# A change to a kernel

A Trainium2 kernel in raw Bass. Each change is traced through the code before it is run; then its result is given, and at the end why.

## The inputs

From the reference program:

~~~python
kernel_name = 'mk_seq_preln_d1_jaxref_r4_537309'
_drawn_inputs = setup_inputs
def setup_inputs(seed: int=0):
    np.random.seed(seed)
    _w = jnp.asarray
    def _L0_attn_setup():
        import jax, jax.numpy as jnp
        import numpy as np
        B, T, E, H = (2, 512, 256, 16)
        D = E // H
        key = jax.random.key(seed)
        k = jax.random.split(key, 6)
        return {'x': jax.random.normal(k[0], (B, T, E), dtype=jnp.float32), 'w_att_val': jax.random.normal(k[1], (H, D, D), dtype=jnp.float32) * (6.0 / D) ** 0.5, 'wv_w': jax.random.normal(k[2], (E, E), dtype=jnp.float32) * E ** (-0.5), 'wv_b': jnp.zeros((E,), dtype=jnp.float32), 'out_w': jax.random.normal(k[3], (E, E), dtype=jnp.float32) * E ** (-0.5), 'out_b': jnp.zeros((E,), dtype=jnp.float32)}
    _L0_attn_in = _L0_attn_setup()
    def _L0_ffn_setup():
        import jax, jax.numpy as jnp
        import numpy as np
        BLOCK = 16
        _GRID = jnp.array([0.0, 0.5, 1.0, 1.5, 2.0, 3.0, 4.0, 6.0], dtype=jnp.float32)
        _MID = jnp.array([0.25, 0.75, 1.25, 1.75, 2.5, 3.5, 5.0], dtype=jnp.float32)
        def fp4_quant_dequant(x):
            shape = x.shape
            xb = x.reshape(shape[:-1] + (shape[-1] // BLOCK, BLOCK))
            scale = jnp.max(jnp.abs(xb), axis=-1, keepdims=True) / 6.0
            scale = jnp.maximum(scale, jnp.float32(1e-12))
            xn = xb / scale
            idx = jnp.searchsorted(_MID, jnp.abs(xn))
            q = _GRID[idx] * jnp.sign(xn) * scale
            return q.reshape(shape)
        def fp4_linear(x, w):
            xq = fp4_quant_dequant(x)
            wq = fp4_quant_dequant(w)
            return jnp.einsum('bsk,nk->bsn', xq, wq)
        key = jax.random.key(seed)
        k1, k2, k3, k4 = jax.random.split(key, 4)
        H, I = (256, 704)
        x = jax.random.normal(k1, (4, 1024, H), dtype=jnp.float32)
        w_gate = jax.random.normal(k2, (I, H), dtype=jnp.float32) * 0.02
        w_up = jax.random.normal(k3, (I, H), dtype=jnp.float32) * 0.02
        w_down = jax.random.normal(k4, (H, I), dtype=jnp.float32) * 0.02
        return {'x': x, 'w_gate': w_gate, 'w_up': w_up, 'w_down': w_down}
    _L0_ffn_in = _L0_ffn_setup()
    _d = {'L0_attn_x': _L0_attn_in['x'], 'L0_attn_w_att_val': _L0_attn_in['w_att_val'], 'L0_attn_wv_w': _L0_attn_in['wv_w'], 'L0_attn_wv_b': _L0_attn_in['wv_b'], 'L0_attn_out_w': _L0_attn_in['out_w'], 'L0_attn_out_b': _L0_attn_in['out_b'], 'L0_ffn_w_gate': _L0_ffn_in['w_gate'], 'L0_ffn_w_up': _L0_ffn_in['w_up'], 'L0_ffn_w_down': _L0_ffn_in['w_down']}
    _x0 = _d['L0_attn_x']
    _d['L0_attn_x'] = jax.random.normal(jax.random.fold_in(jax.random.key(seed), 1), (16, 512, 256), dtype=_x0.dtype)
    del _x0
    return _d
def setup_inputs(seed=0):
    import zlib
    import numpy as np
    out = dict(_drawn_inputs(seed))
    spreads = {'L0_attn_wv_b': (0.0, 0.1), 'L0_attn_out_b': (0.0, 0.1)}
    factors = {}
    for name, (base, spread) in spreads.items():
        noise = np.random.default_rng([zlib.crc32(name.encode()), seed]).standard_normal(out[name].shape)
        drawn = base * np.exp(spread * noise) if base else spread * noise
        out[name] = jnp.asarray(drawn.astype(out[name].dtype))
    for name, factor in factors.items():
        out[name] = (out[name] * factor).astype(out[name].dtype)
    return out
~~~

## The kernel

This version passes the check below. Parts that the changes do not touch are left out, as marked.

~~~python
import concourse.bass as bass
from concourse import mybir
from contextlib import ExitStack
F32 = mybir.dt.float32
F32R = mybir.dt.float32r
ALU = mybir.AluOpType
ACT = mybir.ActivationFunctionType
AX = mybir.AxisListType
P = 128
B, T, E = 16, 512, 256
H, D = 16, 16
I = 704
TT = T // P
TILES = B * TT
HALVES = E // P
# ... lines 16 to 18 left out
PAIRS = 2
# ... lines 20 to 24 left out
SLABS = 2 * I // P * HALVES + HALVES * ((I + P - 1) // P)
UNIT = 3
UNITS = B - 2
# ... lines 28 to 38 left out
    return dve.tensor_scalar(xn_row.rearrange("p (a d h) -> p a d h", d=D, h=HH),
                             x_row.rearrange("p o (a h d) -> p (o a) d h", d=D, h=HH),
                             mean, rstd, ALU.subtract, ALU.mult)
def wait(eng, semaphore, count):
    if not (isinstance(count, int) and count <= 0):
        eng.wait_ge(semaphore, count)
def rounds(eng, body, first, loop, last, unroll=2):
    for n in range(first, unroll * loop[0]):
        body(n, n % 2)
    with eng.Fori(*loop) as b:
        for u in range(unroll):
            body(unroll * b + u, u % 2)
    for n in range(unroll * loop[1], last):
        body(n, n % 2)
def build(nc, x, w_att, wv_w, wv_b, out_w, out_b, w_gate, w_up, w_down, out):
    def dram(name, shape, dt):
        return nc.dram_tensor(name, shape, dt, kind="Internal").ap()
    x_rows = dram("x_rows", [B, HALVES, 4, D, HH, T], F32)
    q_rows = dram("q_rows", [B, HALVES, 2, D, HH, T], F32)
    max_rows = dram("max_rows", [B * QUADS, 2 * QUAD * TT, TT, 32], F32)
    slabs = dram("slabs", [UNITS * UNIT + 4, P, P], F32)
    slabs_kept = dram("slabs_kept", [UNITS * UNIT, P, P], F32)
    whole = ExitStack()
    with whole:
        def sb(name, shape, dt=F32, ctx=whole):
            return ctx.enter_context(nc.sbuf_tensor(name, shape, dt))
        x_all = sb("x_all", [P, TILES, E])
        ident = sb("ident", [P, P])
        xn = sb("xn", [P, TT, E])
        splits = sb("splits", [P, 4, HALVES, T], F32R)
        out_T = sb("out_T", [P, HALVES, E])
        out_bias = sb("out_bias", [P, E])
        minus_half = sb("minus_half", [P, TT])
        eps = sb("eps", [P, TT])
        v_dense = sb("v_dense", [P, TT, E])
        stats = sb("stats", [P, TT, 6])
        mean_var = sb("mean_var", [P, TT, 2])
        rstd = sb("rstd", [P, TT])
        sems = {n: whole.enter_context(nc.semaphore(n)) for n in
                ("bn_done", "mv_done", "rstd_base", "rstd_done", "xn_done", "xh_done", "qh_done",
                 "stored0", "stored1", *(f"stack_loaded{g}" for g in range(QUADS)))}
        with ExitStack() as prep:
# ... lines 81 to 92 left out
            with ExitStack() as ctx:
                attention_block(nc, ctx, x, max_rows, w_gate, w_up, w_down, slabs, slabs_kept, **tiles)
        with ExitStack() as ctx:
            ffn_block(nc, ctx, x_all, ident, minus_half, eps, *ffn_weights(xn, splits), out)
def ffn_weights(xn, splits):
    flat = splits[:, :, :, :].rearrange("p k a t -> p (k a t)").bitcast(F32)
    n = HALVES * 2 * I
    full = I // P
    down = [flat[:, n + k * E:n + (k + 1) * E] for k in range(full)] + [xn[:, k, :] for k in range(len(FK) - full)]
# ... lines 102 to 104 left out
def load_stacks(sp, b, g, x_stack, q_stack, x_rows, q_rows, stored, stack_loaded):
    a, h0 = g * QUAD // HH, g * QUAD % HH
    sp.wait_ge(stored[a], STORES * (b + 1))
    for m in range(ROWS):
        h = h0 + PAIRS * m
        src = x_rows[bass.ds(b, 1), a, :, :, h:h + PAIRS, :]
        sp.dma_start(row_tile(x_stack[g], m).bitcast(F32),
                     src.rearrange("o k d h t -> (o k d) h t")).then_inc(stack_loaded[g], 16)
        src = q_rows[bass.ds(b, 1), a, :, :, h:h + PAIRS, :]
        for k in range(2):
            sp.dma_start(row_tile(q_stack[g], m)[2 * D * k:2 * D * k + 2 * D, :, :].bitcast(F32),
                         src.rearrange("o k d h t -> (o k d) h t")).then_inc(stack_loaded[g], 16)
def first_block(nc, ctx, x, w_att, wv_w, wv_b, out_w, out_b,
# ... lines 118 to 135 left out
    bn_done, mv_done, rstd_base, rstd_done, xn_done, xh_done, qh_done = (
        sems[n] for n in ("bn_done", "mv_done", "rstd_base", "rstd_done", "xn_done", "xh_done",
# ... lines 138 to 147 left out
    TURNS = [([vw_dh[:, n, a * P:(a + 1) * P] for a in range(HALVES) for n in range(HALVES)],
# ... lines 149 to 151 left out
    with nc.Block() as block:
        @block.sync
        def _(sp):
            def load_x(at, n, loaded):
                sp.dma_start(x_all[:, at * TT:(at + n) * TT, :],
                             x[at:at + n].rearrange("b (s p) e -> p (b s) e", p=P)).then_inc(loaded, 16)
            def store(a, dst, rows):
                for k, t in enumerate(rows):
                    sp.dma_start(dst[0:1, a, k].rearrange("o d h t -> (o d h) t"), t[:, a, :].bitcast(F32))\
                      .then_inc(stored[a], 16)
            load_x(0, 1, x_first)
            sp.dma_start(vw[:, :, :], wv_w.rearrange("(n p) e -> p n e", p=P)).then_inc(vw_loaded, 16)
            sp.dma_start(v_bias[:, :], wv_b.partition_broadcast(P)).then_inc(bias_loaded, 16)
            load_x(1, 1, x_second)
            sp.dma_start(ow[:, :, :], out_w.rearrange("(n p) e -> p n e", p=P)).then_inc(ow_loaded, 16)
            sp.dma_start(out_bias[:, :], out_b.partition_broadcast(P)).then_inc(bias_loaded, 16)
            for a in range(HALVES):
                sp.wait_ge(xl_done, a + 1)
                store(a, x_rows, (xh, xl, xl, xh))
            for a in range(HALVES):
                sp.wait_ge(ql_done, a + 1)
                store(a, q_rows, (qh, ql))
            sp.wait_ge(bias_loaded, 32)
            for g in range(2):
                load_stacks(sp, 0, g, x_stack, q_stack, x_rows, q_rows, stored, stack_loaded)
# ... lines 177 to 197 left out
        def _(act):
            def move(n):
                src, dst, _ = TURNS[n]
                act.wait_ge(turned, n + 1)
                rows = dst.shape[0]
                bank = turn_bank[n % 2][0:rows, 0:len(src), :]
                if len(dst.shape) == 2:
                    bank = bank.rearrange("p n t -> p (n t)")
                elif dst.shape[1] != len(src):
# ... lines 207 to 217 left out
            for a in range(HALVES):
                act.wait_ge(q_made, a + 1)
                act.activation(qh[:, a, :], q_bank[a][:, :], ACT.Copy, scale=D ** -0.5).then_inc(qh_done, 1)
            move(1)
        @block.tensor
        def _(pe):
            def turn(n):
                src, dst, before = TURNS[n]
                pe.wait_ge(*before)
                for k, t in enumerate(src):
# ... lines 228 to 249 left out
        def _(dve):
            def statistics(d):
                wait(dve, mv_done, TT * d)
                for s in range(TT):
                    dve.bn_stats(stats[:, s, :], x_all[:, d * TT + s:d * TT + s + 1, :]).then_inc(bn_done, 1)
            def aggregate(d):
                dve.wait_ge(bn_done, TT * (d + 1))
# ... lines 257 to 277 left out
            statistics(0)
# ... lines 279 to 287 left out
            statistics(1)
# ... lines 289 to 297 left out
def attention_block(nc, ctx, x, max_rows, w_gate, w_up, w_down, slabs, slabs_kept,
# ... lines 299 to 323 left out
    w_raw, w_units, w_level, w_turned = (sb(n, [P, UNIT * P]) for n in ("w_raw", "w_units", "w_level", "w_turned"))
    w_scale, w_inverse = (sb(n, [P, UNIT * P // BLK]) for n in ("w_scale", "w_inverse"))
    tie_down = sb("tie_down", [P, 1])
    scores = [pb(f"scores{k}", [P, T]) for k in range(QUAD)]
    ring = [pb(f"ring{k}", [P, T]) for k in range(4)]
    stack_loaded = [sems[f"stack_loaded{g}"] for g in range(QUADS)]
    max_loaded = [sem(f"max_loaded{g}") for g in range(QUADS)]
    bn_done, mv_done, rstd_base, rstd_done, xn_done, xh_done, qh_done = (
        sems[n] for n in ("bn_done", "mv_done", "rstd_base", "rstd_done", "xn_done", "xh_done",
# ... lines 333 to 337 left out
    x_low, q_low, x_centred = sem("x_low"), sem("q_low"), sem("x_centred")
    bias_added, max_stored = sem("bias_added"), sem("max_stored")
    m_ready, m_used, m_split, m_low, m_turned = (
        sem(n) for n in ("m_ready", "m_used", "m_split", "m_low", "m_turned"))
    s_ready, p_ready, pv_done, pv_begun, pv_ended, pv_summed = (
        sem(n) for n in ("s_ready", "p_ready", "pv_done", "pv_begun", "pv_ended", "pv_summed"))
    misc_ready, kept_used, sum_used, recip_done = (
        sem(n) for n in ("misc_ready", "kept_used", "sum_used", "recip_done"))
    w_copied, w_loaded, w_stored = sem("w_copied"), sem("w_loaded"), sem("w_stored")
    w_peak, w_scaled, w_inverted, w_tied, w_in_units, w_magnified, w_shifted, w_unshifted, w_quantized = (
        sem(n) for n in ("w_peak", "w_scaled", "w_inverted", "w_tied", "w_in_units", "w_magnified",
                         "w_shifted", "w_unshifted", "w_quantized"))
    LAST = B * QUADS - 1
    IN_STEP = {(0, 1): ("x0", "rows3"), (0, 3): ("q0", "x1", "turn0"), (1, 1): ("weights", "rows0"), (1, 3): ("v0", "turn1"),
               (2, 1): ("q1", "rows1"), (2, 3): ("proj0",), (3, 1): ("v1",), (3, 3): ("proj1", "rows2")}
    ALL = [kind for kinds in IN_STEP.values() for kind in kinds]
    PREPARE = ("x0", "q0", "x1", "q1", "v0", "v1")
# ... lines 355 to 369 stand in the diff
    def stands(kind, b):
        if not isinstance(b, int):
            return True
        if b < 0 or b > B:
            return False
        return {0: kind not in FINISH and kind != "weights", B - 1: kind not in PREPARE and kind != "weights",
                B: kind in FINISH}.get(b, True)
    def use(kind, b, kinds=ALL):
        order = [k for k in kinds if stands(k, b)]
        if isinstance(b, int):
            before = sum(stands(k, n) for n in range(b) for k in kinds)
        else:
            before = len(kinds) * b - sum(not stands(k, 0) for k in kinds)
        return before + order.index(kind)
    def uses_before(b, kinds):
        if isinstance(b, int):
            return sum(stands(k, n) for n in range(b) for k in kinds)
        return len(kinds) * b - sum(not stands(k, 0) for k in kinds)
    def in_ring(tile, b):
# ... lines 389 to 395 left out
        if kind == "max":
            return 0 <= QUADS * b + g + 2 < B * QUADS and (b >= 0 or g >= 2)
        return 0 <= QUADS * b + g + n - 1 < B * QUADS and (b < B or n == 0)
# ... lines 399 to 405 left out
    def room(tiles, b):
        counts, sample = {}, {}
        for tile in tiles:
            n, c, probe = AT[tile], b, b if isinstance(b, int) else 2
            while True:
                n -= len(ring)
                if n < 0:
                    n, c, probe = n + len(TILES_IN_RING), c - 1, probe - 1
                if isinstance(b, int) and c < -1:
                    break
                if in_ring(TILES_IN_RING[n], c):
                    semaphore, count = emptied(TILES_IN_RING[n], c)
                    size = emptied(TILES_IN_RING[n], probe)[1]
                    if semaphore not in counts or size > sample[semaphore]:
                        counts[semaphore], sample[semaphore] = count, size
                    break
        return list(counts.items())
    def prepared(c):
# ... lines 424 to 437 stand in the diff
    def head_of(place):
        return 2 * (place % ROWS) + place // ROWS
    with nc.Block() as block:
        @block.gpsimd
        def _(pool):
            def fill(n, at, value):
                wait(pool, pool_set, n)
                pool.memset(at, value).then_inc(pool_set, 1)
                return n + 1
            def set_up():
                n = 0
                for u in range(2):
                    n = fill(n, max_stack[u][:, :, :].bitcast(F32), 0.0)
                n = fill(n, one[:, :], 1.0)
                n = fill(n, tie_down[:, :], TIE_DOWN)
                n = fill(n, max_ones[:, :, :].bitcast(F32), 0.0)
                for m in range(ROWS):
                    n = fill(n, max_ones[KM * m:KM * m + 2, :, :].bitcast(F32), 1.0)
                for k in range(QUADS):
                    n = fill(n, v[k][:, :, :, D:VW], 0.0)
# ... lines 458 to 460 left out
            def deviation(d):
# ... lines 462 to 476 left out
            def ready_values(b, g, first):
# ... lines 478 to 483 left out
                at = x_all[:, bass.ds(i, 1), :].rearrange("p o e -> p (o e)")
                pool.tensor_tensor(at, at, out_bias[:, :], ALU.add).then_inc(bias_added, 1)
# ... lines 486 to 492 left out
            def split(kind, b):
                a = int(kind[1])
                at, high, low, high_done, low_done = (
# ... lines 496 to 499 left out
                pool.tensor_tensor(high[:, a, :], at[:, :], one[:, :].broadcast_to([P, T]), ALU.mult).then_inc(high_done, 1)
                pool.wait_ge(high_done, HALVES * (b + 1) + a + 1)
                pool.tensor_tensor(low[:, a, :], at[:, :], high[:, a, :].bitcast(F32), ALU.subtract)\
                    .then_inc(low_done, 1)
            def normalize(d, s):
                if s == 0:
                    pool.wait_ge(rstd_done, d + 1)
                    pool.wait_ge(misc_ready, use("x1", d - 2) + 1)
# ... lines 508 to 516 left out
            def weights(task, b):
                if task == "tie":
                    pool.wait_ge(w_peak, b + 1)
                    pool.tensor_tensor(w_raw[:, :], w_raw[:, :], tie_down[:, :].broadcast_to([P, UNIT * P]), ALU.mult).then_inc(w_tied, 1)
                elif task == "units":
# ... lines 522 to 529 left out
            def batch(b):
                first = isinstance(b, int) and b == 0
                last = isinstance(b, int) and b == B - 1
                for g in range(QUADS):
                    for j in range(TT):
                        for task in POOL_STEP.get((g, j), ()):
                            if task == "maxima":
                                if not (last and g == 3):
                                    split_maxima(QUADS * b + g + 1, (g + 1) % QUADS, first and g == 0)
                            elif task[:6] == "values":
                                ready_values(b, int(task[6]), first)
                            elif task == "halves":
                                if not (first and g == 0):
                                    add_halves(QUADS * b + g - 1, (g - 1) % QUADS)
                            elif task in ("tie", "units", "quantized"):
                                if quantizing(b):
                                    weights(task, b)
                            elif task == "deviation":
                                if prepared(b + 2):
                                    deviation(b + 2)
                            elif task[:6] == "normal":
                                if prepared(b + 2):
                                    normalize(b + 2, int(task[6]))
                            elif prepared(b + 1):
                                split(task, b)
            pool.memset(w_turned[:, :], 0.0).then_inc(w_stored, 16)
# ... lines 556 to 563 stand in the diff
        @block.sync
        def _(sp):
            def store(c, a, dst, name, rows):
                sp.wait_ge(x_low if name[0] == "x" else q_low, HALVES * (c - 1) + a + 1)
                for k, t in enumerate(rows):
                    sp.dma_start(dst[bass.ds(c, 1), a, k].rearrange("o d h t -> (o d h) t"),
                                 t[:, a, :].bitcast(F32)).then_inc(stored[a], 16)
            def store_half(c, a):
                store(c, a, x_rows, f"x{a}", (xh, xl, xl, xh))
                store(c, a, q_rows, f"q{a}", (qh, ql))
            def batch(b):
                last = isinstance(b, int) and b == B - 1
                for g in range(QUADS):
                    i = QUADS * b + g
                    if not last:
                        if g % 2 == 0:
                            store_half(b + 1, g // 2)
                        sp.wait_ge(s_ready, QUAD * TT * (i + 1))
                        load_stacks(sp, b + 1, g, x_stack, q_stack, x_rows, q_rows, stored, stack_loaded)
                        if g == 3 and quantizing(b + 1):
                            sp.wait_ge(w_quantized, b + 1)
                            load_weights(b + 1)
                        if g == 1 and stands("weights", b):
                            store_weights(b)
            def load_weights(b):
                sp.dma_start(w_raw[:, :].rearrange("p (s c) -> p s c", c=P),
                             slabs[bass.ds(UNIT * b, UNIT)].rearrange("s p c -> p s c")).then_inc(w_loaded, 16)
            def store_weights(b):
                sp.wait_ge(kept_used, use("weights", b, BY_ACT) + 1)
                sp.dma_start(slabs_kept[bass.ds(UNIT * (b - 1), UNIT)].rearrange("s p c -> p s c"),
                             w_turned[:, :].rearrange("p (s c) -> p s c", c=P)).then_inc(w_stored, 16)
            for g in range(2, QUADS):
                load_stacks(sp, 0, g, x_stack, q_stack, x_rows, q_rows, stored, stack_loaded)
# ... lines 597 to 604 stand in the diff
            sp.wait_ge(w_stored, 16 * (1 + UNITS))
            sp.wait_ge(w_loaded, 16 * (UNITS + 1))
            gate_up_kept = slabs_kept[0:2 * I // P * HALVES].rearrange("(r a) p c -> a p r c", a=HALVES)
            for a in range(HALVES):
                sp.dma_start(gate_up_T[:, a, :].rearrange("p (r c) -> p r c", c=P), gate_up_kept[a])\
                  .then_inc(ffn_loaded, 16)
            down_kept = slabs_kept[2 * I // P * HALVES:SLABS].rearrange("(n k) p c -> k p n c", n=HALVES)
            for k, (_, width) in enumerate(FK):
                sp.dma_start(down_T[k][0:width, :].rearrange("p (n c) -> p n c", c=P), down_kept[k, 0:width])\
                  .then_inc(ffn_loaded, 16)
            batch(B - 1)
            sp.wait_ge(ffn_loaded, 16 * (HALVES + len(FK)))
        @block.tensor
        def _(pe):
            def max_scores(b, g, n):
                c, q = b + (g + 2) // QUADS, (g + 2) % QUADS
                p, s = divmod(n, TT)
                tiles = [("max", g, ROWS * n + m) for m in range(ROWS)]
                if n == 0:
                    pe.wait_ge(stack_loaded[q], STACK * (c + 1))
                for semaphore, count in room(tiles, b):
                    pe.wait_ge(semaphore, count)
# ... lines 627 to 653 left out
            def prepare(kind, c):
# ... lines 655 to 662 left out
                else:
                    pe.wait_ge(kept_used, use("x1", c - 1, BY_ACT) + 1)
# ... lines 665 to 693 left out
            def turn_weights(b):
                out = bank("weights")
                pe.wait_ge(w_quantized, b)
                for s in range(UNIT):
# ... lines 698 to 716 left out
                        pe.wait_ge(max_loaded[g], 16 * ROWS * (b + 1))
                    for p in range(PAIRS):
                        key_scores(i, g, j, p, start)
                    if ahead:
                        max_scores(b, g, PAIRS * j + 1)
                    if j == 0 and not start:
                        weigh_values(b, g, True)
                    if j == 2:
                        weigh_values(b, g, False)
                    for kind in IN_STEP.get((g, j), ()):
                        if stands(kind, b):
                            other(kind, b)
            def batch(b):
                for g in range(QUADS):
                    quad(b, g, isinstance(b, int) and b == 0, isinstance(b, int) and b == B - 1)
            for g in range(2):
                for n in range(PAIRS * TT):
# ... lines 734 to 741 stand in the diff
            for kind in [kind for kind in ALL if kind in FINISH]:
                other(kind, B)
        @block.scalar
        def _(act):
            def exponentials(i, j, start):
                for k in range(QUAD):
                    act.wait_ge(s_ready, QUAD * (TT * i + j) + k + 1)
                    if k == 0 and j % 2 == 0 and not start:
                        act.wait_ge(pv_done, 2 * (i - 1) + 1 + j // 2)
                    act.activation(probs[j][:, k, :], scores[k][:, :], ACT.Exp).then_inc(p_ready, 1)
            def end_half(i, g):
                act.wait_ge(pv_done, 2 * i + 2)
                wait(act, pv_summed, i)
                act.activation(pv_more[:, :], bank(("pv", (g + 1) % QUADS, 0))[:, :], ACT.Copy).then_inc(pv_ended, 1)
            def begin_half(i, g):
                act.wait_ge(pv_done, 2 * i + 1)
                act.activation(pv_rows[g % 2][:, :], bank(("pv", g, 1))[:, :], ACT.Copy).then_inc(pv_begun, 1)
# ... lines 759 to 761 left out
            def keep_weights(b):
                act.wait_ge(misc_ready, use("weights", b) + 1)
                act.wait_ge(w_stored, 16 * b)
                act.activation(w_turned[:, :], bank("weights")[:, 0:UNIT * P], ACT.Copy).then_inc(kept_used, 1)
            def weight_magnitude(b):
                act.wait_ge(w_in_units, b + 1)
                act.activation(w_level[:, :], w_units[:, :], ACT.Abs, scale=2.0 ** 22).then_inc(w_magnified, 1)
            def keep(kind, c):
# ... lines 770 to 772 left out
                    wait(act, x_low, HALVES * (c - 2) + a + 1)
                    act.activation(raw_x[a][:, :], bank(kind)[:, :], ACT.Copy).then_inc(kept_used, 1)
                else:
                    wait(act, q_low, HALVES * (c - 1) + a)
                    act.activation(raw_q[:, :], bank(kind)[:, :], ACT.Copy, scale=D ** -0.5).then_inc(kept_used, 1)
            def quad(b, g, first, last):
                i = QUADS * b + g
                for j in range(TT):
                    exponentials(i, j, first and g == 0)
                    if j == 0 and not (first and g == 0):
                        end_half(i - 1, (g - 1) % QUADS)
                    if j == 2:
                        begin_half(i, g)
                    for kind in IN_STEP.get((g, j), ()):
                        if stands(kind, b) and kind[:4] == "turn":
                            turn(kind, b)
                        if stands(kind, b) and kind[0] in "xq":
# ... lines 790 to 797 stand in the diff
                        load_maxima(i + 1, (g + 1) % QUADS)
            def store_maxima(i, g):
                act.wait_ge(m_turned, i + 1)
                act.dma_start(max_rows[bass.ds(i, 1)].rearrange("o c r t -> (o r) c t"), max_turned[g % 2][:, :])\
                   .then_inc(max_stored, 16)
            def load_maxima(i, g):
                act.wait_ge(max_stored, 16 * (i + 1))
                if isinstance(i, int) and i < 2:
                    act.wait_ge(pool_set, ZEROED)
                rows = max_rows[bass.ds(i, 1)].rearrange("o (l h s) r t -> (o l) h (s r t)", l=2, h=QUAD)
                for m in range(ROWS):
                    act.dma_start(max_stack[g % 2][KM * m:KM * m + 2, :, :].bitcast(F32),
                                  rows[:, PAIRS * m:PAIRS * m + PAIRS, :]).then_inc(max_loaded[g], 16)
            def load_x(c):
# ... lines 812 to 819 stand in the diff
                full, rest = I // P, I % P
                tiles = 2 * I // P
                gate_up = slabs[0:HALVES * tiles].rearrange("(r a) p c -> a p r c", a=HALVES)
                down = slabs[HALVES * tiles:SLABS].rearrange("(n k) p c -> n p k c", n=HALVES)
                filler = slabs[SLABS:].rearrange("(r a) p c -> a p r c", a=HALVES)
                for a in range(HALVES):
                    cols = slice(a * P, (a + 1) * P)
                    act.dma_start(gate_up[a][:, 0:full, :], w_gate[0:full * P, cols].rearrange("(r p) c -> p r c", p=P))\
                       .then_inc(w_copied, 16)
                    act.dma_start(gate_up[a][:, full + 1:tiles, :],
                                  w_up[P - rest:I, cols].rearrange("(r p) c -> p r c", p=P)).then_inc(w_copied, 16)
                act.dma_start(slabs[HALVES * full:HALVES * full + HALVES, 0:rest].rearrange("a p c -> p a c"),
                              w_gate[full * P:I, :].rearrange("p (a c) -> p a c", c=P)).then_inc(w_copied, 16)
                act.dma_start(slabs[HALVES * full:HALVES * full + HALVES, rest:P].rearrange("a p c -> p a c"),
                              w_up[0:P - rest, :].rearrange("p (a c) -> p a c", c=P)).then_inc(w_copied, 16)
                for n in range(HALVES):
                    act.dma_start(down[n][:, 0:full, :],
                                  w_down[n * P:(n + 1) * P, 0:full * P].rearrange("p (k c) -> p k c", c=P))\
                       .then_inc(w_copied, 16)
                last = down[:, :, full, :].rearrange("n p c -> p n c")
                part = w_down[:, full * P:I].rearrange("(n p) c -> p n c", p=P)
                act.dma_start(last[:, :, 0:rest], part).then_inc(w_copied, 16)
                act.dma_start(last[:, :, rest:P], part[:, :, 0:P - rest]).then_inc(w_copied, 16)
                for at, src, n in ((0, w_gate, full), (full, w_up, 1)):
# ... lines 844 to 855 stand in the diff
            turn("turn0", B)
            turn("turn1", B)
        @block.vector
        def _(dve):
            def reduce_max(i, g, k):
                n, m = divmod(k, ROWS)
                p, s = divmod(n, TT)
                at = TT * (PAIRS * m + p) + s
                tile = bank(("max", (g - 2) % QUADS, k))
                dve.wait_ge(m_ready, QUAD * TT * i + k + 1)
                dve.tensor_reduce(neg_max[g % 2][:, at:at + 1], tile[:, :],
                                  AX.X, ALU.max, negate=True).then_inc(m_used, 1)
            def turn_maxima(i, g, start):
                dve.wait_ge(m_low, i + 1)
                if not start:
                    dve.wait_ge(max_stored, 16 * (i - 1))
                dve.transpose(max_turned[g % 2][:, :], max_cols[g % 2][:, :]).then_inc(m_turned, 1)
            def statistics(d, tiles):
                wait(dve, mv_done, TT * d)
                dve.wait_ge(x_loaded, 16 * (d - 1))
                for s in tiles:
                    dve.bn_stats(stats[:, s, :], x_all[:, bass.ds(d * TT + s, 1), :]).then_inc(bn_done, 1)
            def aggregate_waits(d):
                dve.wait_ge(bn_done, TT * (d + 1))
# ... lines 880 to 883 left out
            def weights(task, b):
                if task == "peak":
                    dve.wait_ge(w_loaded, 16 * (b + 1))
                    dve.tensor_reduce(w_scale[:, :], blocks(w_raw[:, :]), AX.X, ALU.max, apply_absolute_value=True)\
                       .then_inc(w_peak, 1)
                elif task == "scale":
# ... lines 890 to 892 left out
                elif task in ("shift", "unshift"):
                    before, after = (w_magnified, w_shifted) if task == "shift" else (w_shifted, w_unshifted)
# ... lines 895 to 917 left out
            def add_residual(kind, b):
                dve.wait_ge(misc_ready, use(kind, b) + 1)
                dve.wait_ge(bias_added, TT * b)
                at = x_all[:, bass.ds(TT * (b - 1) + 2 * int(kind[4]), 2), :]
                dve.tensor_tensor(at, bank(kind)[:, :].rearrange("p (s e) -> p s e", e=E), at, ALU.add)\
# ... lines 923 to 930 left out
            def quad(b, g, first, last):
                i = QUADS * b + g
                ahead = not (last and g >= 2)
                turning = not (last and g == 3)
                norm = prepared(b + 2)
                for j in range(TT):
                    for s in range(TT):
                        if s == 2 and norm and (g, j) == AGGREGATE:
                            aggregate_waits(b + 2)
                        if ahead:
                            reduce_max(i + 2, (g + 2) % QUADS, TT * j + s)
                        if s == 2 and quantizing(b) and (g, j) in WEIGHTS:
                            weights(WEIGHTS[g, j], b)
                        if j == 0 and s == 3 and turning:
                            turn_maxima(i + 1, (g + 1) % QUADS, first and g == 0)
                        if s == 2 and norm and (g, j) == AGGREGATE:
                            aggregate()
                    for kind in IN_STEP.get((g, j), ()):
# ... lines 949 to 955 stand in the diff
            for g in range(2):
                for k in range(QUAD * TT):
                    reduce_max(g, g, k)
# ... lines 959 to 966 stand in the diff
                other(kind, B)
def ffn_block(nc, ctx, x_all, ident, minus_half, eps, gate_up_T, down_T, out):
    def sb(name, shape, dt=F32):
        return ctx.enter_context(nc.sbuf_tensor(name, shape, dt))
    def pb(name, shape):
        return ctx.enter_context(nc.psum_tensor(name, shape, F32))
    def sem(name):
        return ctx.enter_context(nc.semaphore(name))
    def pair(name, shape, dt=F32):
        return [sb(f"{name}{u}", shape, dt) for u in range(2)]
    stats, mean_var, rstd = pair("f_stats", [P, 6]), pair("f_mean_var", [P, 2]), pair("f_rstd", [P, 1])
    xn, xq, x_T = pair("f_xn", [P, E]), pair("f_xq", [P, E]), pair("f_x_T", [P, HALVES, P])
    x_units, x_mag, x_level = pair("x_units", [P, E]), pair("x_mag", [P, E]), pair("x_level", [P, E])
    x_scale, x_inverse = pair("x_scale", [P, E // BLK]), pair("x_inverse", [P, E // BLK])
    gate = pair("gate", [P, 2, CH])
    h, hq, h_T = pair("h", [P, I]), pair("hq", [P, I]), pair("h_T", [P, len(FK), P])
    h_units, h_mag, h_level = pair("h_units", [P, I]), pair("h_mag", [P, I]), pair("h_level", [P, I])
# ... lines 984 to 1000 left out
    with nc.Block() as block:
        @block.gpsimd
        def _(pool):
            def deviation(n, u):
# ... lines 1005 to 1011 left out
            def scale_back(n, level, scale, out, step, freed, freed_by, done):
                pool.wait_ge(step, S * (n + 1))
                wait(pool, freed, freed_by)
                pool.tensor_tensor(blocks(out), blocks(level), spread(scale, BLK), ALU.mult).then_inc(done, 1)
            def body(n, u):
                if exists(n + 4):
                    deviation(n + 4, u)
# ... lines 1019 to 1026 left out
        def _(dve):
            def amax(n, src, scale, step, freed):
                wait(dve, freed, n - 1)
                dve.tensor_reduce(scale, blocks(src), AX.X, ALU.max, apply_absolute_value=True)\
                   .then_inc(step, 1)
            def scale_of(n, scale, step):
                dve.wait_ge(step, S * n + 1)
                dve.tensor_scalar(scale, scale, 1.0 / 6.0, SCALE_MIN, ALU.mult, ALU.max).then_inc(step, 1)
            def invert(n, scale, inverse, step):
                dve.wait_ge(step, S * n + 2)
                dve.reciprocal(inverse, scale).then_inc(step, 1)
            def in_units(n, src, inverse, units, step):
                dve.wait_ge(step, S * n + 3)
                dve.scalar_tensor_tensor(out=blocks(units), in0=blocks(src), scalar=TIE_DOWN,
                                         in1=spread(inverse, BLK), op0=ALU.mult, op1=ALU.mult)\
                   .then_inc(step, 1)
            def shift(n, mag, units, level, step, mag_done):
                dve.wait_ge(mag_done, n + 1)
                dve.scalar_tensor_tensor(out=level, in0=mag, scalar=SHIFT_MIN, in1=units,
                                         op0=ALU.max, op1=ALU.subtract).then_inc(step, 1)
            def unshift(n, mag, level, step):
# ... lines 1048 to 1050 left out
            def body(n, u):
# ... lines 1052 to 1078 left out
                if has_x:
                    invert(m, xs[0], xs[1], x_step)
                if has_h:
                    invert(n, hs[0], hs[1], h_step)
# ... lines 1083 to 1089 left out
                if exists(n - 2):
                    dve.wait_ge(y_made, n - 1)
                    at = x_all[:, bass.ds(n - 2, 1), :].rearrange("p o e -> p (o e)")
                    dve.tensor_tensor(at, y_bank[:, :], at, ALU.add).then_inc(y_added, 1)
                if has_h:
                    shift(n, hs[3], hs[2], hs[4], h_step, h_mag_done)
                if has_stats and has_x:
                    dve.wait_ge(f_bn, n + 5)
                if has_x:
                    shift(m, xs[3], xs[2], xs[4], x_step, x_mag_done)
# ... lines 1100 to 1103 left out
                if has_h:
                    unshift(n, hs[3], hs[4], h_step)
                if has_x:
                    unshift(m, xs[3], xs[4], x_step)
            rounds(dve, body, *ROUNDS)
        @block.scalar
        def _(act):
            def magnitude(n, units, mag, step, done):
                act.wait_ge(step, S * n + 4)
                act.activation(mag, units, ACT.Abs, scale=2.0 ** 22).then_inc(done, 1)
            def body(n, u):
                if exists(n - 1):
                    for k in range(2):
                        act.wait_ge(h_turned, 2 * (n - 1) + k + 1)
                        slices = FK[4 * k:4 * k + 4]
                        full = sum(w == P for _, w in slices)
                        a = act.activation(h_T[1 - u][:, 4 * k:4 * k + full, :], h_bank[k][:, 0:full, :],
                                           ACT.Copy)
                        a.then_inc(h_moved, 1)
                        if full < len(slices):
                            w = slices[-1][1]
                            act.activation(h_T[1 - u][0:w, 4 * k + full, :], h_bank[k][0:w, full, :],
# ... lines 1126 to 1141 left out
        def _(pe):
# ... lines 1143 to 1159 left out
            def turn_h(n, u):
                pe.wait_ge(h_quantized, n + 1)
                for k in range(2):
                    wait(pe, h_moved, MOVES * (n - 1) + (1 if k == 0 else MOVES))
                    for s, (at, width) in enumerate(FK[4 * k:4 * k + 4]):
                        m = pe.transpose(h_bank[k][0:width, s, :], hq[u][:, at:at + width], ident[:, :])
                    m.then_inc(h_turned, 1)
            def down(n, u):
                wait(pe, y_added, n)
                for k, (at, width) in enumerate(FK):
# ... lines 1170 to 1185 left out
        def _(sp):
            rows = out.rearrange("b (s p) e -> p (b s) e", p=P)
            with sp.Fori(0, TILES) as n:
                sp.wait_ge(y_added, n + 1)
                sp.dma_start(rows[:, bass.ds(n, 1), :], x_all[:, bass.ds(n, 1), :]).then_inc(stored, 16)
            sp.wait_ge(stored, 16 * TILES)
# ... lines 1192 to 1194 left out
def kernel(**inputs):
# ... lines 1196 to 1201 left out
    for name in _INS:
        a = _np.ascontiguousarray(inputs[name])
        arrays[f"in_{name}_dram"] = a
        args.append(nc.dram_tensor(f"in_{name}_dram", a.shape, _mybir.dt.from_np(a.dtype), kind="ExternalInput").ap())
    for i, (shape, dtype) in enumerate(_OUTS):
        dt = _mybir.dt.from_np(_np.dtype(dtype))
        args.append(nc.dram_tensor(f"out_{i}_dram", shape, dt, kind="ExternalOutput").ap())
# ... lines 1209 to 1212 left out
~~~

## The check

Each version is built for the chip and then run in the instruction-level simulator with its race detector on. The run must end, and the outputs must be finite and agree with the reference within bounds. A version can fail by a data race, a semaphore race, a deadlock, NaN or inf, wrong values, a read of memory that it has not written, or a refusal by the build. The simulator fills memory that was never written with NaN and refuses most reads of bytes that still belong to an earlier tile. The race detector takes semaphore waits and drains, with what follows from them, as order. Queue order serves between TensorE's matmuls and transposes, except in the row-tile case below; on another engine it does not order a compute instruction's write after an earlier compute instruction's read, whatever the distance. It also counts as data races, when nothing orders them, two engines on one PSUM bank and 32-partition quadrant, reads included; two matmuls from different row tiles of one tiling mode into one bank and quadrant; and two Pool instructions in which different Q7 cores both read or both write the same 16 partitions, the cores being counted from each operand's start partition. A wait on an engine's compute instruction covers its earlier compute instructions. Most reads of SBUF or PSUM bytes last written under another tensor's name are refused, padding included.

## Change 1, to the kernel above

~~~diff
--- before.py
+++ after.py
@@ -355,15 +355,18 @@
     FINISH = ("rows3", "turn0", "turn1", "proj0", "proj1")
     BY_ACT = [kind for kind in ALL if kind[0] in "xqw" or kind[:4] == "turn"]
     BY_DVE = [kind for kind in ALL if kind not in BY_ACT]
+    IDLE_AFTER = (0, 2)
     TILES_IN_RING = []
     for g in range(QUADS):
         for j in range(TT):
             TILES_IN_RING += [("max", g, QUAD * j + k) for k in range(QUAD)]
             if j % 2 == 0:
                 TILES_IN_RING.append(("pv", g, j // 2))
+                if (g, j) == IDLE_AFTER:
+                    TILES_IN_RING.append(None)
             else:
                 TILES_IN_RING += IN_STEP[g, j]
-    TILES_IN_RING += [None] * (-len(TILES_IN_RING) % len(ring))
+    assert len(TILES_IN_RING) % len(ring) == 0
     AT = {tile: n for n, tile in enumerate(TILES_IN_RING) if tile}
     def bank(tile):
         return ring[AT[tile] % len(ring)]
@@ -424,14 +427,13 @@
         return not isinstance(c, int) or c < B
     def quantizing(b):
         return not isinstance(b, int) or b < UNITS
-    STATS = [(1, 0), (1, 1), (1, 2), (2, 0)]
-    AGGREGATE = (2, 1)
-    WEIGHTS = {(1, 0): "peak", (1, 1): "scale", (1, 2): "invert", (2, 0): "shift", (2, 1): "unshift"}
-    POOL_STEP = {(0, 0): ("maxima", "values0", "halves", "x0"), (0, 1): ("values1",), (0, 3): ("values2",),
-                 (1, 0): ("maxima", "q0", "values3"), (1, 1): ("halves", "x1"),
-                 (1, 2): ("tie", "units"), (2, 0): ("maxima",),
-                 (2, 1): ("halves",), (2, 2): ("deviation", "quantized"), (2, 3): ("q1",), (3, 0): ("maxima", "normal0"),
-                 (3, 1): ("halves", "normal1"), (3, 2): ("normal2",), (3, 3): ("normal3",)}
+    STATS = {(0, 2): (0, 1), (0, 3): (2, 3)}
+    AGGREGATE = (1, 2)
+    WEIGHTS = {(1, 3): "peak", (2, 0): "scale", (2, 1): "invert", (3, 0): "shift", (3, 1): "unshift"}
+    POOL_STEP = {(0, 0): ("maxima", "values0", "halves", "x0"), (0, 1): ("values1",), (0, 3): ("values2", "values3"),
+                 (1, 0): ("maxima", "q0"), (1, 1): ("halves", "x1"), (1, 3): ("deviation",), (2, 0): ("maxima", "normal0"),
+                 (2, 1): ("halves", "normal1"), (2, 2): ("tie", "units"), (2, 3): ("q1", "normal2"),
+                 (3, 0): ("maxima",), (3, 1): ("halves", "normal3"), (3, 2): ("quantized",)}
     ZEROED = 2
     POOL_SET = ZEROED + 3 + ROWS + 2 * QUADS
     COPIES = 14
@@ -556,8 +558,9 @@
             pool.wait_ge(pool_set, set_up())
             split_maxima(0, 0, True)
             batch(0)
-            with pool.Fori(1, B - 2) as b:
+            with pool.Fori(1, B - 3) as b:
                 batch(b)
+            batch(B - 3)
             batch(B - 2)
             batch(B - 1)
             add_halves(LAST, QUADS - 1)
@@ -597,8 +600,9 @@
             sp.wait_ge(w_copied, 16 * COPIES)
             load_weights(0)
             batch(0)
-            with sp.Fori(1, B - 2) as b:
+            with sp.Fori(1, B - 3) as b:
                 batch(b)
+            batch(B - 3)
             batch(B - 2)
             sp.wait_ge(sum_used, use("v1", B - 2, BY_DVE) + 1)
             gate_up_T, down_T = ffn_weights(xn, splits)
@@ -734,8 +738,9 @@
                     max_scores(-1, g + 2, n)
             pe.wait_ge(pool_set, POOL_SET)
             batch(0)
-            with pe.Fori(1, B - 2) as b:
+            with pe.Fori(1, B - 3) as b:
                 batch(b)
+            batch(B - 3)
             batch(B - 2)
             batch(B - 1)
             weigh_values(B, 0, True)
@@ -790,8 +795,11 @@
                             keep(kind, b + 1)
                         if stands(kind, b) and kind == "weights":
                             keep_weights(b)
-                    if (g, j) == (1, 3) and quantizing(b):
+                    if (g, j) == (2, 3) and quantizing(b):
                         weight_magnitude(b)
+                    if (g, j) == (1, 0) and prepared(b + 3):
+                        act.wait_ge(bn_done, TT * (b + 3))
+                        load_x(b + 3)
                     if j == 0 and not (last and g == 3):
                         store_maxima(i + 1, (g + 1) % QUADS)
                     if j == 1 and not (last and g == 3):
@@ -812,8 +820,6 @@
                 act.dma_start(x_all[:, bass.ds(TT * c, TT), :],
                              x[bass.ds(c, 1)].rearrange("o (s p) e -> p (o s) e", p=P)).then_inc(x_loaded, 16)
             def batch(b):
-                if prepared(b + 2):
-                    load_x(b + 2)
                 for g in range(QUADS):
                     quad(b, g, isinstance(b, int) and b == 0, isinstance(b, int) and b == B - 1)
             def copy_weights():
@@ -844,12 +850,14 @@
                     for a in range(HALVES):
                         act.dma_start(filler[a][:, at:at + n],
                                       src[0:n * P, a * P:(a + 1) * P].rearrange("(r p) c -> p r c", p=P))                           .then_inc(w_copied, 16)
+            load_x(2)
             copy_weights()
             store_maxima(0, 0)
             load_maxima(0, 0)
             batch(0)
-            with act.Fori(1, B - 2) as b:
+            with act.Fori(1, B - 3) as b:
                 batch(b)
+            batch(B - 3)
             batch(B - 2)
             batch(B - 1)
             end_half(LAST, QUADS - 1)
@@ -949,7 +957,7 @@
                         if stands(kind, b):
                             other(kind, b)
                     if norm and (g, j) in STATS:
-                        statistics(b + 2, (STATS.index((g, j)),))
+                        statistics(b + 2, STATS[g, j])
             def batch(b):
                 for g in range(QUADS):
                     quad(b, g, isinstance(b, int) and b == 0, isinstance(b, int) and b == B - 1)
@@ -959,8 +967,9 @@
                 if g == 0:
                     turn_maxima(g, g, True)
             batch(0)
-            with dve.Fori(1, B - 2) as b:
+            with dve.Fori(1, B - 3) as b:
                 batch(b)
+            batch(B - 3)
             batch(B - 2)
             batch(B - 1)
             for kind in ("rows3", "proj0", "proj1"):
~~~

### Trace

1. Hunks in order.
 - Ring: `IDLE_AFTER = (0, 2)` puts the `None` after `("pv", 0, 1)` and no longer at the end, and an assert replaces the padding. Touches the bank index of every later tile.
 - Tables: `STATS` becomes a dict with two tiles at (0,2) and two at (0,3). `AGGREGATE` goes to (1,2). `WEIGHTS` and `POOL_STEP` are re-timed. Touches `stats`, `mean_var`, `rstd`, `xn`, `w_raw`, `w_units`, `w_level`.
 - Pool, SP, PE: `Fori(1, B - 2)` becomes `Fori(1, B - 3)` plus an integer `batch(B - 3)`.
 - ACT: `weight_magnitude` at (2,3). `load_x(b + 3)` at (1,0) behind `bn_done`. `load_x(b + 2)` removed and `load_x(2)` issued once up front. Same loop peel.
 - DVE: `statistics(b + 2, STATS[g, j])` and the same loop peel.

2. Ring size. Does the new assert hold? 16 steps of 4 maxima give 64, 8 pv tiles, and IN_STEP holds 2+3+2+2+2+1+1+2 = 15. Sum 87, plus the `None` gives 88 = 22 × 4. The assert holds and the old padding was also 1.

3. Ring contents. (0,0) takes 0-4, (0,1) 5-10, (0,2) 11-15 with pv at 15, `None` at 16. (0,3) takes 17-20, then q0 21, x1 22, turn0 23. Can the PE overwrite an unread bank? Tile 17 looks at 13, tile 19 looks at 15, tile 20 looks at 16. `room` finds `None` at 16 and steps on to 12 if `in_ring` is false for it. The body of `in_ring` for `None` is left out, but the old list also held a `None` that this walk met. Index 12 is the last occupant of that bank, so the wait is on the right tile. Tile 19 needs the ACT's `begin_half` at j = 2, which follows `exponentials(i, 2)` and waits `pv_done` 2i+1. The PE issues that pv at j = 2, before (0,3). No cycle there.

4. Loads of x. Do two DMAs share `x_loaded` in flight while a wait counts it? DVE waits `x_loaded` at 16·(d−1): d = 2 needs 16, from `load_x(2)`. ACT in batch 0 at (1,0) waits `bn_done` TT·3 = 12. First-block statistics 0 and 1 give 8 and statistics(2) in batch 0 gives 4, all at (0,2) and (0,3). Only then does `load_x(3)` go out, so a `x_loaded` wait for d is always over before load d+1 starts. Middle trip b = 6: `bn_done` 36 = statistics through d = 8, then `load_x(9)`. Last: b = 12 loads 15; b = 13 has `prepared(16)` false since the batch is now an integer. Loads 2 to 15 are 14, and DVE at b = 13 waits 16·14 = 224. Closed. This is what the peel is for: with a symbolic b = 13, `prepared` would return True and load batch 16, past `x_all`.

5. Does the ACT wait on `bn_done` close a cycle? DVE reaches the end of (0,3) after `reduce_max` of tiles the PE produces up to (0,3). The PE needs exponentials of (0,3) at most, which ACT has issued before (1,0). No cycle from these lines.

6. Statistics buffer. `statistics(d)` waits `mv_done` TT·d, from `aggregate` of d−1 at (1,2) one batch earlier. `aggregate_waits` then waits `bn_done` TT·(d+1). Pool's `deviation` at (1,3) comes after (1,2). Its waits are left out. `normalize(d, 0)` at (2,0) waits `misc_ready` for "x1", issued by the PE at (0,3). Closed on the printed lines.

7. Weight chain per batch: peak DVE (1,3), scale (2,0), invert (2,1); Pool tie and units (2,2) with `w_peak` b+1; ACT magnitude (2,3) on `w_in_units` b+1; DVE shift (3,0), unshift (3,1); Pool quantized (3,2). Each producer is at an earlier step than its consumer, or, as tie before units, ahead of it in the same step. SP at g == 3 waits `w_quantized` b+1, then reloads `w_raw`; DVE's next peak is at (1,3) of b+1. No cycle.

8. Peeled batch on SP. Which predicates change between symbolic and integer b = 13? `quantizing(b)` is `not isinstance(b, int) or b < UNITS`, with UNITS = 14. For b = 13 it is True both ways. But SP tests `if g == 3 and quantizing(b + 1)`. Symbolic b = 13 gave True and issued `load_weights(14)`, slabs 42 to 44, which the 46-row `slabs` has room for. Integer b = 13 gives `quantizing(14)`: 14 < 14 is False, so no load is issued.

9. Who counts on that load? Before `batch(B - 1)` SP runs `sp.wait_ge(w_loaded, 16 * (UNITS + 1))` = 240. Count of loads before the change: `load_weights(0)`, batch 0 loads 1, loop b = 1..13 loads 2..14, so 15 loads and 240. After: `load_weights(0)`, batch 0 loads 1, loop b = 1..12 loads 2..13, batch 13 none, batch 14 tests `quantizing(15)` and issues none. That is 14 loads, 16 each: 224.

10. Could another line raise `w_loaded`? The only printed `.then_inc(w_loaded, 16)` is in `load_weights`, and the SP body is printed in full. The passing code reached exactly 240 with its 15 loads, and DVE's `w_loaded` 16·(b+1) wait counts one increment of 16 per load. The wait line stands outside every hunk, so it keeps the value 240. SP stops there with 224 and never moves on.

11. The neighbouring wait `w_stored` 16·(1+UNITS) = 240: Pool's memset adds 16, and `store_weights` runs for b = 1..14, 14 times, since `stands("weights", b)` is True for integer 13 and 14. Total 240, met. So SP passes this one and sticks on the next line.

12. Other engines on the peel: ACT `weight_magnitude`, DVE `weights` and Pool tasks use `quantizing(b)` with b = 13, True. `stands` for 13 and 14 falls to the default True. `use` agrees for integers: the sum over earlier batches equals len·b minus the batch-0 absentees. Nothing else changes its count.

13. Weighing. The load re-timing and the ring shift close on the printed lines. The missing fifteenth weight load does not: SP waits for 240 on a semaphore that ends at 224, on every schedule. No race or bad read was found ahead of it; the unprinted wait lines of `deviation` and the left-out lines of `in_ring` leave a small doubt. The forecast is a hang at the `w_loaded` wait after `batch(B - 2)`.

Verdict before the run: it deadlocks (chance of passing: 3 in 100).

### Result

The version deadlocked.

~~~text
DeadlockException: Deadlock detected!
simulate(): machine quiescent with 5 timeline(s) still parked — deadlock:
  The program has branches, so an instruction said to be still to come may never run.
  Core 0: SP is stuck at I-1209 (DMACopy, kernel.py:613): w_loaded (Sem163) is 224 and must be >= 240. Everything found on this core that adds to it has run; SP I-1103 (DMACopy, kernel.py:592) is the last in program order.
  Core 0: ACT is stuck at I-6239 (EventSemaphore, just before kernel.py:1122): barrier_Pool_Activation_PE_DVE_SP_release (Sem97) is 0 and must be >= 1. PL I-6248 (EventSemaphore, just before kernel.py:1016) would add 4, but comes 1 instruction after I-6247, where PL is stuck; 1 more instruction would add to it.
  Core 0: PE is stuck at I-6241 (EventSemaphore, just before kernel.py:1156): barrier_Pool_Activation_PE_DVE_SP_release (Sem97) is 0 and must be >= 1. PL I-6248 (EventSemaphore, just before kernel.py:1016) would add 4, but comes 1 instruction after I-6247, where PL is stuck; 1 more instruction would add to it.
  Core 0: PL is stuck at I-6247 (EventSemaphore, just before kernel.py:1016): barrier_Pool_Activation_PE_DVE_SP_gather (Sem96) is 3 and must be >= 4. SP I-6244 (Drain, just after kernel.py:617) would add 1, but comes 9 instructions after I-1209, where SP is stuck; 4 more instructions would add to it.
  ... the rest is left out
~~~

## Trying a fix

Steps 8 to 10 found this fault: SP is stuck at kernel.py:613, `w_loaded` 224 against 240, after everything that adds to it has run. The wait must count the `UNITS` loads now issued; restoring the fifteenth would only fetch a slab group that nothing quantizes.

~~~diff
--- before.py
+++ after.py
@@ -608,5 +608,5 @@
             gate_up_T, down_T = ffn_weights(xn, splits)
             sp.wait_ge(w_stored, 16 * (1 + UNITS))
-            sp.wait_ge(w_loaded, 16 * (UNITS + 1))
+            sp.wait_ge(w_loaded, 16 * UNITS)
             gate_up_kept = slabs_kept[0:2 * I // P * HALVES].rearrange("(r a) p c -> a p r c", a=HALVES)
             for a in range(HALVES):
~~~

With `UNITS` = 14 the wait becomes 224, the value the semaphore already reaches, so SP goes on to the loads of `gate_up_T` and `down_T`. The other engines named were parked only at the barrier SP must join. What remains is what lay behind the hang: the copies into `xn` and `splits`, the feed-forward block and the values. The printed orders for those copies are unchanged, so a second fault is possible but less likely. Chance of passing: 88 in 100.

The patched version passed the check.

The pass confirms that the fault was the count: `16 * UNITS` is the total the loads reach, and it still covers all of them. The patch cures the fault and gives up no part of the change. The code shows a place to trim: rows 42 to 45 of `slabs` are still filled but no load reads them now. The patched version was not run on a chip, and no run tested a hunk alone.

## Why change 1 failed

The rule comes from the code and the message: a wait above the total of all increments is never met. Before the change the symbolic loop index protected this wait: `quantizing` is True for any symbolic argument, so `b + 1` past the last unit still issued a load, and the extra rows of `slabs` kept that read in bounds. A chip would hang too, since the Trainium skill's page on debugging hangs lists unsatisfiable semaphore waits as a cause.

The trace in hindsight. The forecast before the run was right, and steps 8 to 10 decided it. Step 3 rested on the left-out body of `in_ring`, and step 6 on `deviation`'s left-out waits. The patched version keeps the moved `None`, the new tables, the early `load_x` and the peeled loops, so its pass settles those doubts for the simulator. It settles nothing about a chip.

To carry over. When an iteration is peeled out of a symbolic loop, evaluate every predicate that treats symbolic and integer indices differently, `b + 1` forms included, and recount each total that a later wait expects.
